# A change to a kernel

A Trainium2 kernel in raw Bass. Each change is traced through the code before it is run; then its result is given, and at the end why.

## The inputs

The reference program's inputs, by name, type and shape:

~~~text
x: float32 [4, 1024, 256]
ctx_1024: float32 [4, 77, 256]
L0_xattn_Wq: float32 [256, 1024]
L0_xattn_bq: float32 [1024]
L0_xattn_Wk: float32 [256, 1024]
L0_xattn_bk: float32 [1024]
L0_xattn_Wv: float32 [256, 1024]
L0_xattn_bv: float32 [1024]
L0_xattn_Wo: float32 [1024, 256]
L0_xattn_bo: float32 [256]
L0_xattn_gamma: float32 [256]
L0_xattn_beta: float32 [256]
L0_ffn_Wg: float32 [256, 32]
L0_ffn_W1: float32 [32, 256, 128]
L0_ffn_W2: float32 [32, 128, 256]
L0_ffn_W3: float32 [32, 256, 128]
L0_ffn_Ws1: float32 [256, 256]
L0_ffn_Ws2: float32 [256, 256]
L0_ffn_Ws3: float32 [256, 256]
~~~

## The kernel

This version passes the check below. Parts that the changes do not touch are left out, as marked.

~~~python
import itertools
from contextlib import ExitStack
import concourse.bass as bass
from concourse import mybir
F32 = mybir.dt.float32
BF16 = mybir.dt.bfloat16
U8 = mybir.dt.uint8
I32 = mybir.dt.int32
U32 = mybir.dt.uint32
ALU = mybir.AluOpType
ACT = mybir.ActivationFunctionType
AX = mybir.AxisListType.X
P = 128
BANK = 512
# ... lines 15 to 17 left out
def attention_moe_kernel(nc, x, ctx, Wq, bq, Wk, bk, Wv, bv, Wo, bo, gamma, beta,
                         Wg, W1, W2, W3, Ws1, Ws2, Ws3, out):
    B, S, D = x.shape
    SK = ctx.shape[1]
# ... lines 22 to 24 left out
    E, _, H = W1.shape
    HS = Ws1.shape[1]
    TOPK = 4
    EPS_LN, EPS_ATT = 1e-5, 1e-3
    T = B * S
# ... lines 30 to 35 left out
    HB = BANK // SK
    SB = -(-NH // HB)
    TG = 4
    GT = TG * P
    NT = T // P
    NG = NT // TG
    CAP = 4 * T * TOPK // E
    REG = CAP + P
    DUMMY = E * REG
    FILLER = DUMMY + P
    TRASH = FILLER + P
    ROW = D + 2 * E
    Y_AT, W_AT = D, D + E
    NX = 8
    BLOCKS = -(-((T * TOPK + E * (P - 1)) // P) // NX) * NX
# ... lines 51 to 55 left out
    YPAIRS = TOPK * T
# ... lines 57 to 62 left out
    assert YPAIRS == NT * GT and NG == 2 * B and KC == 2 and HS == 2 * P and H == P and SB == 3 and BLOCKS <= 2 * P and TG * D == E * E and P % E == 0 and E & (E - 1) == 0
    xt = x.rearrange("b s d -> (b s) d")
    ot = out.rearrange("b s d -> (b s) d")
    lists = nc.dram_tensor("expert_lists", [TRASH + P, ROW], F32, kind="Internal").ap()
    xn2T_d = nc.dram_tensor("xn2T_d", [NG, P, KC * GT], F32, kind="Internal").ap()
    x2_d = nc.dram_tensor("x2_d", [T, D], F32, kind="Internal").ap()
    y_d = nc.dram_tensor("y_d", [YROWS, D], F32, kind="Internal").ap()
    with ExitStack() as stack:
        def sb(name, shape, dt=F32, scope=stack):
            return scope.enter_context(nc.sbuf_tensor(name, shape, dt))
# ... lines 73 to 79 left out
        A = avo[:, :, 0:KC * HK].rearrange("p b (k n) -> p k b n", k=KC)
        VO = avo[:, :, KC * HK:AVO].rearrange("p b (c n) -> p b c n", c=CK)
        MIDDLE = (a_at + (B - 1) * AVO) // EW
        wq_sb = big[:, 0:KC * HD].rearrange("p (k n) -> p k n", k=KC)
        xs = [big[:, KC * HD:KC * HD + TG * D].rearrange("p (t d) -> p t d", t=TG)]
        assert KC * HD + TG * D <= a_at and a_at + B * AVO <= E * EW
# ... lines 86 to 92 stand in the diff
        block_i = sb("block_i", [P, 2])
        block_m = sb("block_m", [P, 2], I32)
        block_e = sb("block_e", [P, 2], I32)
        ln1 = sb("ln1", [P, NT, 2])
        ln1g = sb("ln1g", [P, 2, TG, 2])
        wg = sb("wg", [P, KC, E])
# ... lines 99 to 103 left out
        filler = sb("filler", [P, ROW])
        dummy_rows = sb("dummy_rows", [P, ROW])
        pair = sb("pair", [P, TG, TOPK])
        before_sum = sb("before_sum", [P, 2, E], BF16)
# ... lines 108 to 139 left out
        sg = sm[:, 0, 0:KC * GT].rearrange("p (k n) -> p k n", k=KC)
        sh = sm[:, 1, 0:KC * GT].rearrange("p (k n) -> p k n", k=KC)
# ... lines 142 to 153 left out
        p1 = ExitStack()
        xnT = sb("xnT", [P, 2, KC, P], scope=p1)
        nmax = sb("nmax", [P, 2, NH], scope=p1)
        ssum = sb("ssum", [P, 2, NH], scope=p1)
        sinv = sb("sinv", [P, 2, NH], scope=p1)
        res = sb("res", [P, TG, D], scope=p1)
        scaled = sb("scaled", [P, TG, D], scope=p1)
        xres = sb("xres", [P, 2, TG, D], scope=p1)
        x2 = sb("x2", [P, 2, TG, D], scope=p1)
        rows = sb("rows", [P, 2, TG, ROW], scope=p1)
        xn2T = sb("xn2T", [P, KC, GT], scope=p1)
        st2 = sb("st2", [P, TG, 6], scope=p1)
        mv2 = sb("mv2", [P, TG, 2], scope=p1)
        nw2 = sb("nw2", [P, 4, TG], scope=p1)
        st3 = sb("st3", [P, TG, 6], scope=p1)
        mv3 = sb("mv3", [P, TG, 2], scope=p1)
        nw3 = sb("nw3", [P, 4, TG], scope=p1)
        nmr3 = sb("nmr3", [P, TG], scope=p1)
        logits = sb("logits", [P, TG, E], scope=p1)
        lmax = sb("lmax", [P, TG], scope=p1)
# ... lines 174 to 191 stand in the diff
        nupto = scaled[:, :, :].rearrange("p t d -> p (t d)").rearrange("p (e f) -> p e f", e=E)
        p1.close()
        xblk = sb("xblk", [P, NX, ROW])
        xbT = sb("xbT", [P, 2, KC, P])
        eg = sb("eg", [P, 2, P])
        eh = sb("eh", [P, NH4, P])
# ... lines 198 to 201 left out
        final_at = RING * TOPK * TG * D
        gate_at = final_at + RING * TG * D
        assert gate_at + 2 * KC * GT <= E * EW
        ysum = big[:, 0:final_at].rearrange("p (i t k d) -> p i t k d", i=RING, k=TOPK, t=TG)
        final = big[:, final_at:gate_at].rearrange("p (i t d) -> p i t d", i=RING, t=TG)
        sg_end = big[:, gate_at:gate_at + KC * GT].rearrange("p (k n) -> p k n", k=KC)
        sh_end = [x.rearrange("p (k n) -> p k n", k=KC)
                  for x in (big[:, gate_at + KC * GT:gate_at + 2 * KC * GT], early[:, 1, :, :].rearrange(as_k))]
# ... lines 210 to 217 left out
        def head_scores(h0, h1):
            at = h0 // HB * BANK + h0 % HB * SK
            return scores_ps[:, at:at + (h1 - h0) * SK]
        s = {n: sem(n) for n in """consts_raw consts upto_raw upto_ready
            ld_ctx ld_bias ld_wq ld_wk ld_wk2 ld_wv ld_wo ld_bc ld_small weights ld_base zeroed filled dummy_filled
            p0_psum p0_act p0_dve bo_h_ready bq_ready voT_padded wq_shift_ready wq_shifted
            ln1_stats ln1_aggr ln1_step ln1_ready ln1g_ready pad_ready
            xn_ready xt_psum xnT_sbuf scores_psum nmax_ready exped inverted probs_ready
# ... lines 226 to 233 stand in the diff
            ysum_step""".split()}
        ld_xs = [sem(f"ld_xs{i}") for i in range(NXS)]
        ld_xin = [sem(f"ld_xin{t}") for t in range(TG)]
        ld_xres = [sem(f"ld_xres{p}") for p in range(2)]
        lists_ready = [sem(f"lists_ready{p}") for p in range(2)]
        x2_stored = [sem(f"x2_stored{p}") for p in range(2)]
# ... lines 240 to 247 left out
        def wait(eng, name, n):
            if not isinstance(n, int) or n > 0:
                eng.wait_ge(s[name] if isinstance(name, str) else name, n)
        def counter(eng, name, first, by):
            due = eng.alloc_register(f"due_{name}")
            eng.reg_mov(due, first)
            def wait_due(n):
                if isinstance(n, int):
                    wait(eng, name, n)
                else:
                    eng.wait_ge(s[name], due)
                    eng.reg_add(due, due, by)
            return wait_due
        def ago(j, p, d):
            return j + (p - d) // 2, (p - d) % 2
        def live(j, p):
            return not isinstance(j, int) or 0 <= 2 * j + p < NG
        def tile_ago(j, p, t, d):
            return (*ago(j, p, -((t - d) // TG)), (t - d) % TG)
        def num(j, p, t=None):
            return j * 2 + p if t is None else j * (2 * TG) + (p * TG + t)
        def wrap(n, size):
            return n % size
        def phase1(eng, step, first=1):
# ... lines 272 to 276 left out
            with eng.Fori(first, NG // 2) as j:
# ... lines 278 to 283 left out
        def turns(eng, stages, order, n, load_turn=None):
# ... lines 285 to 292 left out
            with eng.Fori(1, BLOCKS // n) as i:
                turn(i, range(n), lambda q, lag: False)
            turn(BLOCKS // n, range(LAG), lambda q, lag: q >= lag)
        def packed_table(eng, name, row, n):
            assert n // PACK % 2 == 0
            regs = [eng.alloc_register(f"{name}{k}") for k in range(2)]
            def load_turn(i):
                values = {0: eng.snap(regs[0], min_val=0, max_val=2 ** 31 - 1)} if not isinstance(i, int) or i else {}
                def of_block(q):
                    w, byte = (q + PACK) // PACK, (q + PACK) % PACK
                    if w not in values:
                        eng.reg_load([regs[w % 2]], tabp[row:row + 1, bass.ds(i * (n // PACK) + w, 1)])
                        values[w] = eng.snap(regs[w % 2], min_val=0, max_val=2 ** 31 - 1)
# ... lines 306 to 335 left out
        def p0_moved(eng, *qs):
            for e in ("act", "dve"):
                last = max((moved_by[e].index(q) for q in qs if mover[q] == e), default=None)
                if last is not None:
                    eng.wait_ge(s["p0_" + e], last + 1)
        def p0_bank(q):
            return bank(banks[q])
        def phase0_over(eng):
            eng.wait_ge(s["ln1_ready"], 1)
            eng.wait_ge(s["p0_act"], len(moved_by["act"]))
            eng.wait_ge(s["p0_dve"], len(moved_by["dve"]))
        def phase1_over(eng):
            for p in range(2):
# ... lines 349 to 355 stand in the diff
            regs = [eng.alloc_register(f"fill{parts[0][0]}_{k}") for k in range(max(e1 - e0 for e0, e1 in parts))]
            for e0, e1 in parts:
                eng.reg_load(regs[:e1 - e0], fill_at[0:1, e0:e1])
                for r in regs[:e1 - e0]:
                    at = eng.snap(r, min_val=0, max_val=DUMMY - P)
                    eng.dma_start(lists[bass.ds(at, P), :].rearrange("(a b) n -> a (b n)", a=16),
                                  lists[FILLER:FILLER + P, :].rearrange("(a b) n -> a (b n)", a=16)
                                  ).then_inc(s["filled"], 16)
        sums_upto = list(itertools.accumulate(TOPK if g < MID else TOPK - 1 for g in range(NG)))
        def summed(eng, g):
            if g < MID:
                eng.wait_ge(s["ysum_step"], sums_upto[g])
            else:
                eng.wait_ge(s["z_added"], 2 * (g + 1))
# ... lines 370 to 373 left out
        def _(sp):
            def load_w(w_sb, w, name):
                sp.dma_start(w_sb, w.rearrange("(k p) n -> p k n", p=P)).then_inc(s[name], 16)
            def load_xs(g):
                if g >= NXS:
                    sp.wait_ge(s["ln1_stats"], (g - NXS + 1) * TG)
                sp.dma_start(xs[g % NXS], xt[g * GT:(g + 1) * GT, :].rearrange("(t p) d -> p t d", p=P)
# ... lines 381 to 406 left out
            def load_experts(e0, e1, name):
                for k in range(KC):
                    for i, w in enumerate((W1, W3)):
                        at = (2 * k + i) * H
                        sp.dma_start(ew[:, e0:e1, at:at + H], w[e0:e1, k * P:(k + 1) * P, :].rearrange("e p n -> p e n")
# ... lines 412 to 416 left out
            def step(j, p, t):
# ... lines 418 to 422 left out
                jn, pn = ago(j, p, -1)
# ... lines 424 to 426 left out
                if live(j, p):
                    sp.dma_start(y_d[bass.ds(num(j, p, t) * GT, GT), :].rearrange("(p r) d -> p r d", p=P),
                                 zero[:, :].unsqueeze(1).to_broadcast([P, TG, D])).then_inc(s["zeroed"], 16)
                if t == 2 and live(j, p):
                    wait(sp, "x2_ready", num(*ago(j, p, 1)) * TG)
                    sp.dma_start(xres[:, p, :, :], xt[bass.ds(num(j, p) * GT, GT), :]
                                 .rearrange("(t p) d -> p t d", p=P)).then_inc(ld_xres[p], 16)
                if t == 3 and live(*ago(j, p, 1)):
                    jh, ph = ago(j, p, 1)
                    wait(sp, "x2_ready", (num(jh, ph) + 1) * TG)
                    sp.dma_start(x2_d[bass.ds(num(jh, ph) * GT, GT), :].rearrange("(t p) d -> p t d", p=P),
                                 x2[:, ph, :, :]).then_inc(x2_stored[ph], 16)
                if t == 1 and live(*ago(j, p, 2)):
                    jh, ph = ago(j, p, 2)
# ... lines 441 to 455 left out
            def load_x2g(g):
                sp.dma_start(x2g[g], x2_d[g * GT:(g + 1) * GT, :].rearrange("(p t) d -> p t d", p=P)
# ... lines 458 to 469 left out
            def store_base(g):
                wait(sp, "z_added", (g + 1) * 2)
                sp.dma_start(x2_d[g * GT:(g + 1) * GT, :].rearrange("(p t) d -> p t d", p=P), x2g[g]
# ... lines 473 to 496 left out
            def load_turn(i):
# ... lines 498 to 501 left out
                for q in range(NX):
                    at = sp.snap(first_row[q], min_val=0, max_val=DUMMY)
                    wait(sp, "eo_ready", (i - 1) * NX + (q + 1))
                    sp.dma_start(xblk[:, q, :], lists[bass.ds(at, P), :]).then_inc(ld_x[q], 16)
# ... lines 506 to 512 left out
            with sp.Fori(2, NG + 2) as i:
                load_turn(i)
                sp.dma_start(base[:, bass.ds((i - 2) * TG, TG), :], x2_d[bass.ds((i - 2) * GT, GT), :]
# ... lines 516 to 525 left out
            def load_y(g):
                if g >= RING:
                    summed(sp, g - RING)
                sp.dma_start(ysum[:, g % RING, :, :, :], y_d[g * GT * TOPK:(g + 1) * GT * TOPK, :]
                             .rearrange("(p t k) d -> p t k d", t=TG, k=TOPK)).then_inc(ld_y[g % RING], 16)
            def store_final(g):
                summed(sp, g)
                sp.dma_start(ot[g * GT:(g + 1) * GT, :].rearrange("(p t) d -> p t d", p=P), final[:, g % RING, :, :]
# ... lines 534 to 543 left out
        def _(pool):
            kw = dict(allow_small_or_imprecise_dtypes=True)
            raw = [pool.memset(ident[:, :], 0.0),
# ... lines 547 to 549 left out
                   pool.memset(before_sum[:, :, :], 0.0),
                   pool.iota(iota_e[:, :], [[1, E]], base=0, channel_multiplier=0, **kw),
# ... lines 552 to 556 left out
                   pool.iota(pair[:, :, :], [[P * TOPK, TG], [1, TOPK]], base=0, channel_multiplier=TOPK, **kw),
# ... lines 558 to 561 left out
            for rows_sb, at in ((filler, YPAIRS), (dummy_rows, YPAIRS + E * P)):
                pool.iota(rows_sb[:, Y_AT:W_AT], [[P, E]], base=at, channel_multiplier=1, **kw).then_inc(s["consts_raw"], 1)
# ... lines 564 to 567 left out
            pool.wait_ge(s["consts_raw"], len(raw) + 4)
            pool.memset(zero[:, :], 0.0).then_inc(s["consts"], 1)
            def mark_upto():
                phase0_over(pool)
                pool.memset(upto[:, :, :], 1.0).then_inc(s["upto_raw"], 1)
                pool.wait_ge(s["upto_raw"], 1)
# ... lines 574 to 580 stand in the diff
                    pool.indirect_dma_start(
                        out=lists, out_offset=bass.IndirectOffsetOnAxis(ap=slot[:, ph, tt, k:k + 1], axis=0),
                        in_=rows[:, ph, tt, :], in_offset=None).then_inc(lists_ready[ph], 16)
            def step(j, p, t):
                if isinstance(j, int) and num(j, p, t) == TG:
# ... lines 586 to 596 stand in the diff
                    pool.tensor_tensor(e3, e3, sinv[:, t % 2, :].unsqueeze(2).to_broadcast([P, NH, SK]), ALU.mult
                                       ).then_inc(s["probs_ready"], 1)
                if t == 0 and live(*ago(j, p, 1)):
                    jx, px = ago(j, p, 1)
                    wait(pool, ld_xres[px], (jx + 1) * 16)
                    pool.tensor_tensor(xres[:, px, :, :], xres[:, px, :, :],
# ... lines 603 to 609 stand in the diff
            outputs_due = counter(pool, "eo_ready", NX + 1, 1)
            def scatter_block(i, q):
                wait(pool, "yrow_ready", i * NX + (q + 1))
                outputs_due(i * NX + (q + 1))
                pool.indirect_dma_start(
                    out=y_d, out_offset=bass.IndirectOffsetOnAxis(ap=yrow[:, q:q + 1], axis=0),
# ... lines 616 to 621 left out
        def p0_copy(eng, dst, src, bias=None):
            if eng == "act":
# ... lines 624 to 628 left out
            return nc.vector.tensor_scalar(dst, src, bias, None, ALU.add)
# ... lines 630 to 655 left out
        def _(act):
# ... lines 657 to 677 left out
            def take_pos(jr, pr):
                g = num(jr, pr)
                wait(act, "slot_e_ready", g)
                wait(act, "prefix_psum", g + 1)
                nc.scalar.activation(pos[:, :, :].rearrange("p t e -> p (t e)"), m_ps[:, 0:TG * E], ACT.Copy
                                     ).then_inc(s["pos_sbuf"], 1)
# ... lines 684 to 689 left out
            def exp_logits(jr, pr):
                wait(act, "lshifted", num(jr, pr) + 1)
                nc.scalar.activation(lexp[:, :, :], lexp[:, :, :], ACT.Exp).then_inc(s["lexped"], 1)
            def make_rows(jr, pr, tiles):
                for tt in tiles:
                    wait(act, lists_ready[pr], jr * (16 * TG * TOPK))
                    wait(act, "nmr3_ready", num(jr, pr) + 1)
                    nc.scalar.activation(rows[:, pr, tt, 0:D], x2[:, pr, tt, :], ACT.Identity,
                                         scale=nw3[:, 2, tt:tt + 1], bias=nmr3[:, tt:tt + 1]
                                         ).then_inc(s["rows_ready"], 1)
# ... lines 700 to 722 left out
            for q in moved_by["act"]:
# ... lines 724 to 734 left out
                for t, at in enumerate(exps_at):
                    if q in at:
                        c = at.index(q)
# ... lines 738 to 745 left out
            def step(j, p, t):
                if isinstance(j, int) and 0 <= num(j, p, t) < 2:
                    return
                g1, g2 = ago(j, p, 1), ago(j, p, 2)
# ... lines 750 to 752 left out
                if t == 3 and live(*g2):
                    take_pos(*g2)
                if t == 0 and live(*g2):
                    move_xn2T(*g2, 0)
                if live(j, p):
                    move_xnT(jn, pn, tn)
                if t == 1 and live(*g2):
                    exp_logits(*g2)
                if live(j, p):
                    exp_scores(j, p, t)
                if t == 3 and live(*g1):
                    make_rows(*g1, (0, 1))
# ... lines 765 to 768 left out
                if t == 0 and live(*g2):
                    take_logits(*g2)
                if t == 3 and live(*g1):
                    make_rows(*g1, (2, 3))
# ... lines 773 to 783 left out
            last_group = NG // 2 - 1, 1
            shared_silu(1, 1)
            make_rows(*last_group, range(TG))
            move_xn2T(*last_group, 0)
            move_xn2T(*last_group, 1, o_ps)
            wait(act, "inverted", NT)
            nc.scalar.activation(ssum[:, 0, 0:1], zero[:, 0:1], ACT.Exp)
            take_logits(*last_group)
            exp_logits(*last_group)
            take_pos(*last_group)
# ... lines 794 to 811 left out
            def move_eo(b, q, e):
# ... lines 813 to 815 left out
                nc.scalar.activation(eo[:, x, :], bank(6 + q % 2)[:, 0:D], ACT.Copy,
                                     scale=xblk[:, x, bass.ds(e + W_AT, 1)]).then_inc(s["eo_ready"], 1)
# ... lines 818 to 822 left out
        def rsqrt(dve, name, base, var, eps, w):
            def after(i):
                dve.wait_ge(s[name], base + i)
            nc.vector.tensor_scalar(w[:, 0, :], var, eps, None, ALU.add).then_inc(s[name], 1)
# ... lines 827 to 830 left out
            nc.vector.tensor_scalar(w[:, 2, :].bitcast(I32), w[:, 1, :].bitcast(I32), -1.0, float(RSQRT_SEED),
                                    ALU.mult, ALU.add).then_inc(s[name], 1)
            for k in range(NEWTON):
                after(3 + 3 * k)
                nc.vector.tensor_tensor(w[:, 3, :], w[:, 2, :], w[:, 2, :], ALU.mult).then_inc(s[name], 1)
                after(4 + 3 * k)
                nc.vector.scalar_tensor_tensor(w[:, 1, :], w[:, 3, :], -0.5, w[:, 0, :], ALU.mult, ALU.mult
                                               ).then_inc(s[name], 1)
                after(5 + 3 * k)
                nc.vector.scalar_tensor_tensor(w[:, 2, :], w[:, 1, :], 1.5, w[:, 2, :], ALU.add, ALU.mult
                                               ).then_inc(s[name], 1)
        @block.vector
        def _(dve):
# ... lines 844 to 850 left out
            def shift_wq():
                dve.wait_ge(s["p0_act"], moved_by["act"].index(("wq", HP - 1)) + 1)
                dve.wait_ge(s["bq_ready"], 1)
                nc.vector.scalar_tensor_tensor(wq_shift[:, :], wq_sum[:, :], -1.0 / D, bq_d[:, :], ALU.mult, ALU.add
                                               ).then_inc(s["wq_shift_ready"], 1)
                dve.wait_ge(s["wq_shift_ready"], 1)
                for j in range(HP):
                    nc.vector.tensor_scalar(wqT[:, j, :], wqT[:, j, :], wq_shift[:, j:j + 1], None, ALU.add
                                            ).then_inc(s["wq_shifted"], 1)
            nc.vector.memset(voT[:, :, HK:HKP], 0.0).then_inc(s["voT_padded"], 1)
            def norm1(half):
# ... lines 862 to 870 left out
                nc.vector.scalar_tensor_tensor(w[:, 3, :], mean, -1.0, w[:, 2, :], ALU.mult, ALU.mult
                                               ).then_inc(s["ln1_step"], 1)
                dve.wait_ge(s["ln1_step"], done + RSQRT_OPS + 2)
                nc.vector.tensor_scalar(of_half[:, :, 1], w[:, 3, :], 1.0, None, ALU.add).then_inc(s["ln1_ready"], 1)
            def group_ln1(j, p):
# ... lines 876 to 878 left out
                nc.vector.tensor_scalar(ln1g[:, p, :, :], ln1[:, bass.ds(wrap(num(j, p), NG) * TG, TG), :], 1.0, None, ALU.mult
                                        ).then_inc(s["ln1g_ready"], 1)
            def maxima(j, p, t):
                n = num(j, p, t)
                wait(dve, "exped", (n - 1) * SB)
                for i, (h0, h1) in enumerate(((0, 2 * HB), (2 * HB, NH))):
# ... lines 885 to 889 left out
                    nc.vector.tensor_reduce(mx.rearrange("p (b h) -> p b h", b=2) if i == 0 else mx, sc, AX, ALU.max,
# ... lines 891 to 898 left out
            for q in products:
                if q == ("k", 1):
                    p0_moved(dve, ("bias",))
                    nc.vector.tensor_scalar(bq_d[:, :], biasT[:, 0:HP], 1.0 / D, None, ALU.mult
                                            ).then_inc(s["bq_ready"], 1)
                    nc.vector.tensor_scalar(bo_h[:, :], biasT[:, 3 * HP:NB], 1.0 / NH, None, ALU.mult
# ... lines 905 to 931 left out
            res_stats_due = counter(dve, "res_stats", 4 * TG, TG)
            x2_stats_due = counter(dve, "x2_stats", 4 * TG, TG)
            probs_due = counter(dve, "prob_ready", 3, 1)
            tops_due = counter(dve, "top_ready", 3 * TG, TG)
# ... lines 936 to 940 left out
            def second_center(jh, ph):
                g = num(jh, ph)
                for t in range(TG):
                    wait(dve, "mv2_ready", g * TG + (t + 1))
                    wait(dve, "x2_ready", (g - 1) * TG + (t + 1))
                    nc.vector.scalar_tensor_tensor(scaled[:, t, :], res[:, t, :], mv2[:, t, 0:1], gamma_b[:, :],
                                                   ALU.subtract, ALU.mult).then_inc(s["scaled_ready"], 1)
            def second_scale(jh, ph):
                g = num(jh, ph)
                wait(dve, "mv2_ready", (g + 1) * TG)
                rsqrt(dve, "ln2_step", g * RSQRT_OPS, mv2[:, :, 1], EPS_ATT, nw2)
            def residual(jh, ph):
# ... lines 953 to 955 left out
                for t in range(TG):
                    wait(dve, "scaled_ready", g * TG + (t + 1))
                    wait(dve, x2_stored[ph], jh * 16)
                    wait(dve, "rows_ready", (g - 1) * TG)
                    nc.vector.scalar_tensor_tensor(x2[:, ph, t, :], scaled[:, t, :], nw2[:, 2, t:t + 1],
                                                   xres[:, ph, t, :], ALU.mult, ALU.add).then_inc(s["x2_ready"], 1)
# ... lines 962 to 969 left out
            def third_scale(jh, ph):
                g = num(jh, ph)
                wait(dve, "rows_ready", g * TG)
# ... lines 973 to 975 left out
                nc.vector.scalar_tensor_tensor(nmr3[:, :], mv3[:, :, 0], -1.0, nw3[:, 2, :], ALU.mult, ALU.mult
                                               ).then_inc(s["nmr3_ready"], 1)
            def over_e(a):
                return a.unsqueeze(2).to_broadcast([P, TG, E])
            def shift_logits(jh, ph):
                g = num(jh, ph)
                wait(dve, "logits_sbuf", g + 1)
                nc.vector.tensor_reduce(lmax[:, :], logits[:, :, :], AX, ALU.max).then_inc(s["lmax_ready"], 1)
                wait(dve, "lmax_ready", g + 1)
                nc.vector.tensor_tensor(lexp[:, :, :], logits[:, :, :], over_e(lmax[:, :]), ALU.subtract
                                        ).then_inc(s["lshifted"], 1)
            def choose(jh, ph):
                g = num(jh, ph)
                wait(dve, "lexped", g + 1)
                nc.vector.tensor_reduce(lsum[:, :], lexp[:, :, :], AX, ALU.add).then_inc(s["lsum_ready"], 1)
# ... lines 991 to 998 stand in the diff
                tops_due((g + 1) * TG)
                for t in range(TG):
                    nc.vector.max_index(topi[:, t, :], top[:, t, :], prob[:, t, :]).then_inc(s["topi_ready"], 1)
            def mark(jh, ph):
                g = num(jh, ph)
# ... lines 1004 to 1054 stand in the diff
                                        ).then_inc(s["picked_ready"], 1)
                wait(dve, "picked_ready", g + 1)
                nc.vector.tensor_reduce(slotf[:, :, :], picked[:, :, :, :], AX, ALU.add).then_inc(s["slotf_ready"], 1)
                wait(dve, "slotf_ready", g + 1)
                nc.vector.tensor_scalar(slot[:, ph, :, :], slotf[:, :, :], trash_p[:, 0:1], None, ALU.add
# ... lines 1060 to 1066 stand in the diff
                    shift_logits(*g2)
                if live(j, p):
                    maxima(j, p, t)
                if isinstance(j, int) and num(j, p) == 0:
                    stats1(NXS + 2 * (t - 2))
# ... lines 1072 to 1080 stand in the diff
                    choose(*g2)
                    mark(*g2)
                if t == 2 and live(*g1):
                    second_center(*g1)
                    second_scale(*g1)
# ... lines 1086 to 1093 stand in the diff
                    wait(dve, "scaled_ready", m + 1 - TG)
                    wait(dve, "out_psum", m + 1)
                    nc.vector.tensor_tensor(res[:, tm, :], o_ps[:, 0:D], xn[:, tm, :], ALU.add
                                            ).then_inc(s["res_ready"], 1)
                    wait(dve, "res_ready", m + 1)
                    nc.vector.bn_stats(st2[:, tm, :], res[:, tm, :]).then_inc(s["res_stats"], 1)
                if t == 0 and live(*g2):
                    g = num(*g2)
                    wait(dve, "xn2T_stored", g * 16)
                    wait(dve, "xn2T_psum", g * 2 + 2)
                    nc.vector.tensor_copy(xn2T[:, :, 2 * P:4 * P], m_ps.rearrange("p (k n) -> p k n", k=KC)
# ... lines 1105 to 1110 stand in the diff
                    third_norm(*g1)
            phase1(dve, step, 2)
            drain(step, 0, 1)
            def shared_gate(g, c):
                wait(dve, "z_psum", (g if g <= MID else g - 1) * 2)
                wait(dve, "s_silu", g * 2 + (c + 1))
                sg_in, sh_out = (sg, sh) if g < MID else (sg_end, sh_end[g % 2])
                nc.vector.tensor_tensor(sh_out[:, c, :], sg_in[:, c, :], bank(2 + c), ALU.mult).then_inc(s["s_gated"], 1)
            def add_shared(g):
                wait(dve, ld_x2g[g % 2], 32 if g != 1 else 16)
                for half in range(2):
                    wait(dve, "z_psum", g * 2 + (half + 1))
# ... lines 1123 to 1136 stand in the diff
            shared_gate(1, 0)
            add_shared(0)
            shared_gate(1, 1)
# ... lines 1140 to 1146 stand in the diff
                tab_ops[0] += 1
                dve.wait_ge(s["tab_step"], tab_ops[0])
# ... lines 1149 to 1156 stand in the diff
            tab_op(nc.vector.memset(tabp[:, :], 0))
            tab_op(nc.vector.tensor_scalar(nblk_i[:, 0, :], count[:, :], float(P - 1), None, ALU.add))
            tab_op(nc.vector.tensor_scalar(nblk_i[:, 1, :], nblk_i[:, 0, :], P.bit_length() - 1, None,
                                           ALU.logical_shift_right))
            tab_op(nc.vector.tensor_copy(nblk[:, :], nblk_i[:, 1, :]))
            dve.wait_ge(s["upto_ready"], 1)
            tab_op(nc.vector.tensor_tensor(nupto[:, :, :], upto[:, :, :],
                                           nblk[:, :].unsqueeze(1).to_broadcast([P, E, E]), ALU.mult))
            tab_op(nc.vector.tensor_reduce(blocks_upto[:, :], nupto[:, :, :], AX, ALU.add))
            shared_gate(3, 0)
            tab_op(nc.vector.tensor_tensor(past[:, :, :], blocks_upto[:, :].unsqueeze(1).to_broadcast([P, 2, E]),
                                           block_i[:, :].unsqueeze(2).to_broadcast([P, 2, E]), ALU.is_le))
            tab_op(nc.vector.tensor_tensor(pastn[:, :, :], past[:, :, :],
                                           nblk[:, :].unsqueeze(1).to_broadcast([P, 2, E]), ALU.mult))
            expert, first, at, row, row1, past_end, turn_e, turned = (tabw[:, i, :] for i in range(8))
            tab_op(nc.vector.tensor_reduce(expert, past[:, :, :], AX, ALU.add))
            tab_op(nc.vector.tensor_reduce(first, pastn[:, :, :], AX, ALU.add))
            tab_op(nc.vector.tensor_tensor(at, block_i[:, :], first, ALU.subtract))
            tab_op(nc.vector.tensor_scalar(row, expert, float(REG), None, ALU.mult))
            tab_op(nc.vector.scalar_tensor_tensor(row1, at, float(P), row, ALU.mult, ALU.add))
            tab_op(nc.vector.tensor_scalar(tabf[:, :, 0], row1, float(DUMMY), None, ALU.min))
            tab_op(nc.vector.tensor_scalar(tabf[:, :, 1], expert, float(E - 1), None, ALU.min))
            tab_op(nc.vector.tensor_scalar(past_end, expert, float(E), None, ALU.is_ge))
            tab_op(nc.vector.tensor_scalar(block_e[:, :], block_m[:, :], E - 1, None, ALU.bitwise_and))
            tab_op(nc.vector.tensor_copy(turn_e, block_e[:, :]))
            tab_op(nc.vector.tensor_tensor(turned, past_end, turn_e, ALU.mult))
# ... lines 1183 to 1192 left out
            def move_block(b, q, e):
# ... lines 1194 to 1202 left out
                nc.vector.tensor_copy(yrow[:, x:x + 1], xblk[:, x, bass.ds(e + Y_AT, 1)]).then_inc(s["yrow_ready"], 1)
            def gate(b, q, _):
                wait(dve, "eo_psum", b + (1 - NH4))
                wait(dve, "eg_ready", b + 1)
                nc.vector.tensor_tensor(eh[:, q % NH4, :], eg[:, q % 2, :], bank(2 + q % 2)[:, P:2 * P], ALU.mult
                                        ).then_inc(s["eh_ready"], 1)
            turns(dve, {0: move_block, AT_UP: gate}, (0, AT_UP), NX, packed_table(dve, "of_w3", 2, NX))
            def sum_group(g):
                p = g % RING
                terms = [base[:, g * TG:(g + 1) * TG, :]] if g < MID else []
                terms += [ysum[:, p, :, k, :] for k in range(TOPK)]
                wait(dve, ld_y[p], (g // RING + 1) * 16)
                so_far, done = terms[0], sums_upto[g] - len(terms) + 1
                for n, term in enumerate(terms[1:]):
# ... lines 1217 to 1222 left out
                    nc.vector.tensor_tensor(out_sb, term, so_far, ALU.add).then_inc(s["ysum_step"], 1)
                    so_far = out_sb
                if g >= MID:
                    wait(dve, "ysum_step", sums_upto[g])
                    wait(dve, stored[p], g // RING * 16)
                    for half in range(2):
                        wait(dve, "z_psum", g * 2 + (half + 1))
                        nc.vector.tensor_tensor(final[:, p, 2 * half:2 * half + 2, :],
                                                bank(z_bank(g) + half).rearrange("p (t d) -> p t d", t=2),
                                                so_far[:, 2 * half:2 * half + 2, :], ALU.add).then_inc(s["z_added"], 1)
# ... lines 1233 to 1250 left out
        def _(pe):
# ... lines 1252 to 1345 left out
            def transpose_rows(jr, pr, half, ps=m_ps):
                for tt in range(2):
                    for k in range(KC):
                        last = transpose(ps[:, (k * 2 + tt) * P:(k * 2 + tt + 1) * P],
                                         rows[:, pr, half * 2 + tt, k * P:(k + 1) * P])
# ... lines 1351 to 1356 left out
            def step(j, p, t):
# ... lines 1358 to 1362 left out
                jh, ph = ago(j, p, 1)
                j2, p2 = ago(j, p, 2)
                if t == 2 and live(j2, p2):
                    wait(pe, "earlier_ready", num(j2, p2))
                    wait(pe, "logits_sbuf", num(j2, p2) + 1)
                    wait(pe, "mask_ready", num(j2, p2) + 1)
                    for tt in range(TG):
                        counts = m_ps[:, tt * E:(tt + 1) * E]
                        mm(counts, before[:, :], mask[:, tt, :], start=True, stop=False)
                        for earlier in range(tt):
                            mm(counts, onesb[:, :], mask[:, earlier, :], start=False, stop=False)
                        last = mm(counts, onesb[:, :], before_sum[:, p2, :], start=False, stop=True)
                    last.then_inc(s["prefix_psum"], 1)
                if t == 0 and live(j2, p2):
                    wait(pe, "pos_sbuf", num(j2, p2))
                    wait(pe, "rows_ready", num(j2, p2) * TG + 2)
                    transpose_rows(j2, p2, 0)
# ... lines 1380 to 1394 left out
                if t == 0 and live(j2, p2):
                    wait(pe, "xn2T_sbuf", num(j2, p2) * 2 + 1)
                    wait(pe, "rows_ready", num(j2, p2) * TG + 4)
                    transpose_rows(j2, p2, 1)
                if live(jm, pm):
                    transpose_probs(jm, pm, tm)
                if t == 0 and live(j2, p2):
                    wait(pe, "xn2T_sbuf", num(j2, p2) * 2 + 2)
# ... lines 1403 to 1438 left out
            def last_rows():
                wait(pe, "pos_sbuf", NG - 1)
                wait(pe, "rows_ready", (NG - 1) * TG + 2)
                transpose_rows(NG // 2 - 1, 1, 0)
                wait(pe, "res_ready", NT)
                wait(pe, "rows_ready", NG * TG)
# ... lines 1445 to 1460 left out
            pe.wait_ge(s["earlier_ready"], NG)
            mm(o_ps[:, 0:E], onesb[:, :], before_sum[:, NG % 2, :], start=True, stop=True
# ... lines 1463 to 1532 left out
~~~

## The check

Each version is built for the chip and then run in the instruction-level simulator with its race detector on. The run must end, and the outputs must be finite and agree with the reference within bounds. A version can fail by a data race, a semaphore race, a deadlock, NaN or inf, wrong values, a read of memory that it has not written, or a refusal by the build. The simulator fills memory that was never written with NaN and refuses most reads of bytes that still belong to an earlier tile.

## Change 1, to the kernel above

~~~diff
--- before.py
+++ after.py
@@ -86,7 +86,7 @@
         ident = sb("ident", [P, P])
         before = sb("before", [P, P], BF16)
         onesb = sb("onesb", [P, P], BF16)
-        iota_e = sb("iota_e", [P, E])
+        iota_e = sb("iota_e", [P, E], BF16)
         region = sb("region", [P, E])
         region0 = sb("region0", [P, E])
         trash_p = sb("trash_p", [P, 1])
@@ -174,18 +174,19 @@
         lsum = sb("lsum", [P, TG], scope=p1)
         linv = sb("linv", [P, TG], scope=p1)
         lexp = sb("lexp", [P, TG, E], scope=p1)
-        prob = sb("prob", [P, TG, E], scope=p1)
         top = sb("top", [P, TG, 8], scope=p1)
         topi = sb("topi", [P, TG, 8], U32, scope=p1)
-        topf = sb("topf", [P, TG, TOPK], scope=p1)
-        onehot = sb("onehot", [P, TG, TOPK, E], scope=p1)
+        topf = sb("topf", [P, TG, TOPK], BF16, scope=p1)
+        onehot = sb("onehot", [P, TG, TOPK, E], BF16, scope=p1)
+        mask2 = sb("mask2", [P, TG, 2, E], BF16, scope=p1)
         mask = sb("mask", [P, TG, E], BF16, scope=p1)
-        gsum = sb("gsum", [P, E], scope=p1)
+        gsum2 = sb("gsum2", [P, 2, E], BF16, scope=p1)
+        gsum = sb("gsum", [P, E], BF16, scope=p1)
+        choice2 = sb("choice2", [P, TG, E], BF16, scope=p1)
+        choice = sb("choice", [P, TG, E], BF16, scope=p1)
         pos = sb("pos", [P, TG, E], scope=p1)
-        valid = sb("valid", [P, TG, E], scope=p1)
         base_e = sb("base_e", [P, TG, E], scope=p1)
         slot_e = sb("slot_e", [P, TG, E], scope=p1)
-        pairs_e = sb("pairs_e", [P, TG, TOPK, E], scope=p1)
         picked = sb("picked", [P, TG, TOPK, E], scope=p1)
         slotf = sb("slotf", [P, TG, TOPK], scope=p1)
         slot = sb("slot", [P, 2, TG, TOPK], U32, scope=p1)
@@ -226,8 +227,8 @@
             pt_psum pT_sbuf out_psum res_ready res_stats mv2_ready scaled_ready ln2_step xb_ready x2_ready
             x2_stats mv3_ready ln3_step nmr3_ready rows_ready xn2T_psum xn2T_sbuf xn2T_stored
             logits_psum logits_sbuf lmax_ready lshifted lexped lsum_ready linv_ready prob_ready top_ready topi_ready
-            topf_ready onehot_ready mask_ready gsum_ready earlier_ready prefix_psum pos_sbuf valid_ready base_ready
-            slot_e_ready picked_ready slotf_ready slot_ready pairs_e_ready rows_of_y_ready pair_ready weights_ready
+            topf_ready onehot_ready mask2_ready mask_ready gsum2_ready gsum_ready earlier_ready prefix_psum pos_sbuf base_ready
+            slot_e_ready picked_ready slotf_ready slot_ready choice2_ready choice_ready rows_of_y_ready pair_ready
             count_psum tab_step fill_ready tab_psum tab_ready
             s_psum s_silu s_gated z_psum z_added
             xbT_psum xbT_sbuf eh_psum eg_ready eh_ready w1_ready w3_ready yrow_ready eo_psum eo_ready
@@ -349,7 +350,7 @@
                 eng.wait_ge(lists_ready[p], 16 * TG * TOPK * NG // 2)
                 eng.wait_ge(x2_stored[p], 16 * NG // 2)
             eng.wait_ge(s["xn2T_stored"], 16 * NG)
-            eng.wait_ge(s["weights_ready"], NG)
+            eng.wait_ge(s["prob_ready"], NG)
             eng.wait_ge(s["xnT_sbuf"], NT + 1)
         SP_FILLS, ACT_FILLS = 21, 26
         def fill_lists(eng, parts):
@@ -574,7 +575,7 @@
                 pool.affine_select(out=upto[:, :, :], in_=upto[:, :, :], compare_op=ALU.is_ge, fill=0.0, base=0,
                                    pattern=[[1, E], [-1, E]], channel_multiplier=0).then_inc(s["upto_ready"], 1)
                 pool.wait_ge(s["ld_bc"], 32)
-            slots_due = counter(pool, "slot_ready", 2, 1)
+            slots_due = counter(pool, "slot_ready", 3, 1)
             def scatter_rows(jh, ph, first, last):
                 for i in range(first, last):
                     tt, k = i // TOPK, i % TOPK
@@ -586,11 +587,7 @@
                     mark_upto()
                 jh, ph = ago(j, p, 3)
                 if t == 0 and live(jh, ph):
-                    wait(pool, "rows_ready", (num(jh, ph) + 1) * TG)
-                    wait(pool, "rows_of_y_ready", num(jh, ph) + 1)
-                    wait(pool, "weights_ready", num(jh, ph) + 1)
-                    slots_due(num(jh, ph) + 1)
-                    scatter_rows(jh, ph, 0, 6 if live(j, p) else 1)
+                    scatter_rows(jh, ph, 4, 7 if live(j, p) else 5)
                 if live(j, p):
                     wait(pool, "inverted", num(j, p, t) + 1)
                     e3 = sm[:, t % 2, 0:HK].rearrange("p (h k) -> p h k", h=NH)
@@ -603,7 +600,14 @@
                                        beta_b[:, :].unsqueeze(1).to_broadcast([P, TG, D]), ALU.add
                                        ).then_inc(s["xb_ready"], 1)
                 if t < 3 and live(jh, ph):
-                    scatter_rows(jh, ph, *((6 if live(j, p) else 1, 9), (9, 13), (13, 16))[t])
+                    scatter_rows(jh, ph, *((7 if live(j, p) else 5, 8), (8, 12), (12, 16))[t])
+                j2, p2 = ago(j, p, 2)
+                if t == 3 and live(j2, p2):
+                    wait(pool, "rows_ready", (num(j2, p2) + 1) * TG)
+                    wait(pool, "rows_of_y_ready", num(j2, p2) + 1)
+                    wait(pool, "prob_ready", num(j2, p2) + 1)
+                    slots_due(num(j2, p2) + 1)
+                    scatter_rows(j2, p2, 0, 4)
             phase1(pool, step, 2)
             drain(step, 0, 2 * TG + 2)
             pool.wait_ge(s["zeroed"], 16 * NT)
@@ -991,8 +995,9 @@
                 wait(dve, "lsum_ready", g + 1)
                 nc.vector.reciprocal(linv[:, :], lsum[:, :]).then_inc(s["linv_ready"], 1)
                 wait(dve, "linv_ready", g + 1)
-                nc.vector.tensor_tensor(prob[:, :, :], lexp[:, :, :], over_e(linv[:, :]), ALU.mult
-                                        ).then_inc(s["prob_ready"], 1)
+                wait(dve, lists_ready[ph], jh * (16 * TG * TOPK))
+                prob = rows[:, ph, :, W_AT:ROW]
+                nc.vector.tensor_tensor(prob, lexp[:, :, :], over_e(linv[:, :]), ALU.mult).then_inc(s["prob_ready"], 1)
                 probs_due(g + 1)
                 for t in range(TG):
                     nc.vector.max(top[:, t, :], prob[:, t, :]).then_inc(s["top_ready"], 1)
@@ -1004,51 +1009,52 @@
                 wait(dve, "topi_ready", (g + 1) * TG)
                 nc.vector.tensor_copy(topf[:, :, :], topi[:, :, 0:TOPK]).then_inc(s["topf_ready"], 1)
                 wait(dve, "topf_ready", g + 1)
-                nc.vector.tensor_tensor(onehot[:, :, :, :].rearrange("p t k e -> p (t k) e"),
-                                        iota_e[:, :].unsqueeze(1).to_broadcast([P, TG * TOPK, E]),
-                                        topf[:, :, :].rearrange("p t k -> p (t k)").unsqueeze(2)
-                                        .to_broadcast([P, TG * TOPK, E]), ALU.is_equal).then_inc(s["onehot_ready"], 1)
-                wait(dve, "onehot_ready", g + 1)
-                with nc.allow_low_precision(reason="sums of at most one 1"):
-                    nc.vector.tensor_reduce(mask[:, :, :], onehot[:, :, :, :].rearrange("p t k e -> p t e k"), AX,
-                                            ALU.add).then_inc(s["mask_ready"], 1)
-                wait(dve, "mask_ready", g + 1)
-                wait(dve, "prefix_psum", g)
-                nc.vector.tensor_reduce(gsum[:, :], mask[:, :, :].rearrange("p t e -> p e t"), AX, ALU.add
-                                        ).then_inc(s["gsum_ready"], 1)
-                wait(dve, "gsum_ready", g + 1)
-                nc.vector.tensor_tensor(before_sum[:, 1 - ph, :], before_sum[:, ph, :], gsum[:, :], ALU.add
-                                        ).then_inc(s["earlier_ready"], 1)
-            def label_pairs(jh, ph):
-                g = num(jh, ph)
-                wait(dve, "pair_ready", g)
-                nc.vector.tensor_tensor(pairs_e[:, :, :, :].rearrange("p t k e -> p (t k) e"),
-                                        onehot[:, :, :, :].rearrange("p t k e -> p (t k) e"),
-                                        pair[:, :, :].rearrange("p t k -> p (t k)").unsqueeze(2)
-                                        .to_broadcast([P, TG * TOPK, E]), ALU.mult).then_inc(s["pairs_e_ready"], 1)
-                wait(dve, "pairs_e_ready", g + 1)
-                nc.vector.tensor_scalar(pair[:, :, :], pair[:, :, :], float(GT * TOPK), None, ALU.add).then_inc(s["pair_ready"], 1)
+                with nc.allow_low_precision(reason="whole numbers below 256"):
+                    nc.vector.tensor_tensor(onehot[:, :, :, :].rearrange("p t k e -> p (t k) e"),
+                                            iota_e[:, :].unsqueeze(1).to_broadcast([P, TG * TOPK, E]),
+                                            topf[:, :, :].rearrange("p t k -> p (t k)").unsqueeze(2)
+                                            .to_broadcast([P, TG * TOPK, E]), ALU.is_equal).then_inc(s["onehot_ready"], 1)
+                    wait(dve, "onehot_ready", g + 1)
+                    nc.vector.tensor_tensor(mask2[:, :, :, :], onehot[:, :, 0:2, :], onehot[:, :, 2:4, :], ALU.add
+                                            ).then_inc(s["mask2_ready"], 1)
+                    wait(dve, "mask2_ready", g + 1)
+                    wait(dve, "prefix_psum", g)
+                    nc.vector.tensor_tensor(mask[:, :, :], mask2[:, :, 0, :], mask2[:, :, 1, :], ALU.add
+                                            ).then_inc(s["mask_ready"], 1)
+                    wait(dve, "mask_ready", g + 1)
+                    nc.vector.tensor_tensor(gsum2[:, :, :], mask[:, 0:2, :], mask[:, 2:4, :], ALU.add
+                                            ).then_inc(s["gsum2_ready"], 1)
+                    wait(dve, "gsum2_ready", g + 1)
+                    nc.vector.tensor_tensor(gsum[:, :], gsum2[:, 0, :], gsum2[:, 1, :], ALU.add
+                                            ).then_inc(s["gsum_ready"], 1)
+                    wait(dve, "gsum_ready", g + 1)
+                    nc.vector.tensor_tensor(before_sum[:, 1 - ph, :], before_sum[:, ph, :], gsum[:, :], ALU.add
+                                            ).then_inc(s["earlier_ready"], 1)
             def label_rows(jh, ph):
                 g = num(jh, ph)
-                wait(dve, "pairs_e_ready", g + 1)
+                with nc.allow_low_precision(reason="whole numbers below 256"):
+                    wait(dve, "onehot_ready", g + 1)
+                    nc.vector.scalar_tensor_tensor(choice2[:, :, :], onehot[:, :, 2, :], 2.0, onehot[:, :, 1, :],
+                                                   ALU.mult, ALU.add).then_inc(s["choice2_ready"], 1)
+                    wait(dve, "choice2_ready", g + 1)
+                    nc.vector.scalar_tensor_tensor(choice[:, :, :], onehot[:, :, 3, :], 3.0, choice2[:, :, :],
+                                                   ALU.mult, ALU.add).then_inc(s["choice_ready"], 1)
+                wait(dve, "choice_ready", g + 1)
+                wait(dve, "pair_ready", g)
                 wait(dve, lists_ready[ph], jh * (16 * TG * TOPK))
-                with nc.allow_low_precision(reason="whole numbers, sums of one of them and zeros"):
-                    nc.vector.tensor_reduce(rows[:, ph, :, Y_AT:W_AT],
-                                            pairs_e[:, :, :, :].rearrange("p t k e -> p t e k"), AX, ALU.add
-                                            ).then_inc(s["rows_of_y_ready"], 1)
-                nc.vector.tensor_tensor(rows[:, ph, :, W_AT:ROW], prob[:, :, :], mask[:, :, :], ALU.mult
-                                        ).then_inc(s["weights_ready"], 1)
+                nc.vector.tensor_tensor(rows[:, ph, :, Y_AT:W_AT], choice[:, :, :], over_e(pair[:, :, 0]), ALU.add
+                                        ).then_inc(s["rows_of_y_ready"], 1)
+                wait(dve, "rows_of_y_ready", g + 1)
+                nc.vector.tensor_scalar(pair[:, :, :], pair[:, :, :], float(GT * TOPK), None, ALU.add).then_inc(s["pair_ready"], 1)
             def place(jh, ph):
                 g = num(jh, ph)
                 wait(dve, "pos_sbuf", g + 1)
-                nc.vector.tensor_scalar(valid[:, :, :], pos[:, :, :], float(CAP), None, ALU.is_lt
-                                        ).then_inc(s["valid_ready"], 1)
                 nc.vector.tensor_tensor(base_e[:, :, :], pos[:, :, :],
                                         region[:, :].unsqueeze(1).to_broadcast([P, TG, E]), ALU.add
                                         ).then_inc(s["base_ready"], 1)
                 wait(dve, "base_ready", g + 1)
-                nc.vector.tensor_tensor(slot_e[:, :, :], base_e[:, :, :], valid[:, :, :], ALU.mult
-                                        ).then_inc(s["slot_e_ready"], 1)
+                nc.vector.scalar_tensor_tensor(slot_e[:, :, :], pos[:, :, :], float(CAP), base_e[:, :, :], ALU.is_lt, ALU.mult
+                                               ).then_inc(s["slot_e_ready"], 1)
                 wait(dve, "slot_e_ready", g + 1)
                 nc.vector.tensor_tensor(picked[:, :, :, :], onehot[:, :, :, :],
                                         slot_e[:, :, :].unsqueeze(2).to_broadcast([P, TG, TOPK, E]), ALU.mult
@@ -1060,7 +1066,7 @@
                                         ).then_inc(s["slot_ready"], 1)
             def step(j, p, t):
                 n = num(j, p, t)
-                g1, g2, g3 = (ago(j, p, d) for d in (1, 2, 3))
+                g1, g2 = (ago(j, p, d) for d in (1, 2))
                 if isinstance(j, int) and 0 <= n < 2:
                     return
                 if t == 1 and live(*g2):
@@ -1072,9 +1078,6 @@
                     stats1(NXS + 2 * (t - 2) + 1)
                 if isinstance(j, int) and n == TG:
                     norm1(1)
-                if t == 0 and live(*g3):
-                    label_rows(*g3)
-                    place(*g3)
                 if t == 1 and live(*ago(j, p, -1)) and live(j, p):
                     group_ln1(*ago(j, p, -1))
                 if t == 1 and live(*g2):
@@ -1086,8 +1089,8 @@
                     residual(*g1)
                 if t == 3 and live(*g1):
                     third_scale(*g1)
-                if t == 3 and live(*g2):
-                    label_pairs(*g2)
+                if t == 3 and live(*g2) or t == 1 and live(*g2) and not live(j, p):
+                    label_rows(*g2)
                 jm, pm, tm = tile_ago(j, p, t, 2)
                 if live(jm, pm):
                     m = num(jm, pm, tm)
@@ -1105,6 +1108,8 @@
                                           ).then_inc(s["xn2T_sbuf"], 1)
                 if live(j, p):
                     invert(j, p, t)
+                if t == 3 and live(*g2):
+                    place(*g2)
                 if t == 1 and live(*g1):
                     second_norm(*g1)
                 if t == 2 and live(*g1):
@@ -1123,14 +1128,12 @@
                     to = x2g[g][:, 2 * half:2 * half + 2, :].rearrange("p t d -> p (t d)")
                     nc.vector.tensor_tensor(to, to, bank(4 + half), ALU.add).then_inc(s["z_added"], 1)
             before_last, last_group = (NG // 2 - 1, 0), (NG // 2 - 1, 1)
-            label_pairs(*before_last)
-            label_rows(*before_last)
             dve.wait_ge(s["pt_psum"], NT * 3)
+            second_center(*last_group)
+            place(*before_last)
             shared_gate(0, 0)
-            place(*before_last)
+            second_scale(*last_group)
             shared_gate(0, 1)
-            second_center(*last_group)
-            second_scale(*last_group)
             residual(*last_group)
             third_norm(*last_group)
             third_scale(*last_group)
@@ -1140,7 +1143,8 @@
             shift_logits(*last_group)
             choose(*last_group)
             mark(*last_group)
-            label_pairs(*last_group)
+            label_rows(*last_group)
+            place(*last_group)
             tab_ops = [0]
             def tab_op(ins):
                 ins.then_inc(s["tab_step"], 1)
@@ -1149,8 +1153,6 @@
             dve.wait_ge(s["count_psum"], 1)
             tab_op(nc.vector.tensor_scalar(count[:, :], o_ps[:, 0:E], float(CAP), None, ALU.min))
             nc.vector.tensor_tensor(fill_at[:, :], count[:, :], region0[:, :], ALU.add).then_inc(s["fill_ready"], 1)
-            label_rows(*last_group)
-            place(*last_group)
             shared_gate(2, 0)
             shared_gate(2, 1)
             add_shared(1)
~~~

### Trace

1. Hunks in order.
 - `iota_e` becomes BF16.
 - `prob`, `valid` and `pairs_e` go. `topf`, `onehot` and `gsum` become BF16. `mask2`, `gsum2`, `choice2` and `choice` are added.
 - Semaphores: `valid_ready`, `pairs_e_ready` and `weights_ready` go; `mask2_ready`, `gsum2_ready`, `choice2_ready` and `choice_ready` come.
 - `phase1_over` waits on `prob_ready`.
 - Pool: `slots_due` starts at 3. Scatters 0 to 3 move to t==3, two groups back.
 - `choose` writes probabilities into `rows[:, ph, :, W_AT:ROW]`.
 - `mark` sums by adds. `label_pairs` is folded into `label_rows`. `place` fuses the compare.
 - DVE step and tail are reordered.

2. Sizes. `TG * D == E * E`, KC=2 and P=128 give D=256, E=32. The removed fp32 tiles are 512+512+2048 bytes and `onehot` halves from 2048. The additions are 512 (`mask2`), 128 (`gsum2`), 256 and 256. Space shrinks. The count of semaphores rises by one; the full list is left out, so nothing is claimed there.

3. BF16 exactness. `iota_e` and `topf` hold 0..31, `onehot` and `mask` hold 0 or 1, `choice` holds 0..3, `gsum` at most 4. `before_sum` was already BF16 and grows to at most NT; `BLOCKS <= 2 * P` keeps NT below 64. All are exact. Low-precision outputs of the adds are inside `allow_low_precision`. Pool's iota into BF16 carries `allow_small_or_imprecise_dtypes`. Left-out users of `iota_e` cannot be checked.

4. Is the y row the same? Before: the sum over k of `onehot*pair[p,t,k]`, with `pair` = 512t + 4p + k + 2048g. Now: `choice` = 1·onehot1 + 2·onehot2 + 3·onehot3, plus `pair[:, :, 0]` = 512t + 4p + 2048g. For an expert chosen as k=2 both give +2. For unchosen experts the value differs (it was 0), but `yrow` reads column `e + Y_AT` of a row lying in expert e's list, so only chosen columns are used.

5. Weights without the mask: `move_eo` takes `xblk[:, x, e + W_AT]`, again e's own list, where the old factor was 1. Filler and dummy rows are separate tiles. A row over CAP goes to trash as before: `(pos < CAP) * base_e` is 0 there. Equal.

6. Does `choose(g)` overwrite W columns still being scattered? Parity ph was last scattered for g-2. The wait is `lists_ready[ph], jh * 256`; each group adds 16 scatters of 16 = 256, so all jh earlier groups have landed. DMA completion at the full count is what the Trainium skill requires in its DMA page. Pool issues the last scatters of g-2 at group g+1, t==2, while `choose(g)` stands at group g+2, t==1. No cycle. `max` and `max_index` read that slice after `probs_due` and `top_ready`.

7. Same-engine hazards. The Vector page warns that DVE order alone does not make a read after write safe. In `mark`: onehot, mask2, mask, gsum2, gsum and before_sum each have a wait on the preceding semaphore. In `label_rows`: choice2 then choice then rows_of_y, each waited; the `pair` update waits `rows_of_y_ready`, and the next read waits `pair_ready, g`. In `place`, the fused op reads `base_e` after `base_ready`. `pos` is overwritten only after `slot_e_ready >= g`, and that increment now belongs to the op that reads it last.

8. PE against `mask` and `before_sum`: `wait(dve, "prefix_psum", g)` precedes the write of `mask`, and `before_sum[1-ph]` was last read by prefix g-1, which that wait covers. `mask2` is not read by PE. `onehot` is rewritten by `mark(g+1)` at group g+3, t==1, after `place(g)` waited `picked_ready`.

9. Pool's counter. First loop trip j=2, p=0, t==3: j2 is group 2, needing `slot_ready` 3; the register starts at 3. Next p=1: group 3, needing 4. One call per group, so the start 3 is right. Groups 0 and 1 use integers at groups 2 and 3.

10. Scatter ranges. Live: 0–4 at t==3, then 4–7, 7–8, 8–12, 12–16. Drained: 0–4, 4–5, 5–8, 8–12, 12–16. Each of 16 once. The old drain had to reach NG+2, t==2 to finish the last group, so its bound `2 * TG + 2` is inclusive; the last group's 0–4 falls at NG+1, t==3, inside it.

11. Does DVE label each group once? In the loop, t==3. Drain bound 1 is inclusive by the same reading, giving t=0 and 1 of group NG. There `t == 1 and live(*g2) and not live(j, p)` labels NG-2, after `choose` and `mark` in that step. `place(*before_last)` and both calls for the last group follow in the tail. Before group 0, `g2` is not live. Each once.

12. Cycle at t==3? DVE `place(g)` waits `pos_sbuf` g+1. ACT does `take_pos` first at t==3, waiting `slot_e_ready` g (the previous group's place) and `prefix_psum` g+1, which PE does at t==2 after `mark` at t==1. DVE reaches `place` after `invert`, so ACT's exp and Pool's multiply for t==3 are not held by it. Pool's scatter comes after its own t==3 multiply and waits on `place`, which does not wait on Pool's later work. Closed.

13. Does `slot[:, ph]` get overwritten while g-2's scatter reads it? `place(g)` follows `label_rows(g)` on DVE, whose `lists_ready[ph]` wait covers g-2. In the tail the same order holds: before_last is labelled in the drain, last just before its place.

14. Tail order. `second_center(*last_group)` needs mv2 from `second_norm` in drain t==1 and x2 of the group before; both precede. `place(*before_last)` now stands before `shared_gate(0, 0)`. Could PE or ACT need `s_gated` 1 first? The relevant tail lines of PE are left out. It formerly stood before `shared_gate(0, 1)`, so only a wait on the first gate could matter. `place(*last_group)` now precedes count and `fill_ready`; ACT shows `take_pos(*last_group)` directly after `exp_logits`, with nothing waiting on `fill_ready` between. PE's prefix for the last group is left out; no printed wait closes a cycle.

15. `phase1_over`: `lists_ready` totals imply slot, rows_of_y and prob of all groups, since Pool waits on them before scattering. Dropping `weights_ready` loses no access, as its write is gone. `nupto` aliases `scaled`, which precedes the resized tiles of `p1`, so its offset within `p1` holds.

16. Weighing. No printed line yields a fault. The riskiest new access is the early write of probabilities into `rows`, closed by `wait(dve, lists_ready[ph], jh * (16 * TG * TOPK))`. The remaining doubt is the tail order against left-out PE lines. The forecast is a pass.

Verdict before the run: it passes the check (chance of passing: 85 in 100).

### Result

The version passed the check. It also gave the right result on a Trainium2 chip.

## Why change 1 passed

A near version failed with a data race:

~~~text
RaceCondition: Single-core race (core 0)
WRITE(slot) without proper synchronization with prior op READ(slot) that updates lists_ready0 to 272, but this WRITE only waited on lists_ready0 >= 256.
Prior Instruction I-1459 :  PL DMACopy out=[dt.float32@expert_lists_set:[[320, 70016], [1, 320]]] in=[dt.float32@rows_set:[[2560, 128], [1, 320]], dt.uint32@slot_set:[[32, 128], [1, 1]], R[Pool_last_index_1457]] queue=qPoolDynamic mode=Copy oob_is_err=True cce_op=AluOpType.bypass single_packet=False ant_dge_precooked=False  update:S[lists_ready0]+=16
[cut]
~~~

From that version to this one:

~~~diff
--- before.py
+++ after.py
@@ -576,5 +576,5 @@
                                    pattern=[[1, E], [-1, E]], channel_multiplier=0).then_inc(s["upto_ready"], 1)
                 pool.wait_ge(s["ld_bc"], 32)
-            slots_due = counter(pool, "slot_ready", 2, 1)
+            slots_due = counter(pool, "slot_ready", 3, 1)
             def scatter_rows(jh, ph, first, last):
                 for i in range(first, last):
~~~

The easiest place to break is Pool's gate on `slot`. The change moves scatters 0 to 3 of a group from `ago(j, p, 3)` at `t == 0` to `ago(j, p, 2)` at `t == 3`. Pool's loop is `phase1(pool, step, 2)`, so its first `slots_due` in the loop was for group 4 - 3 = 1, needing `slot_ready` 2. Now it is for group 4 - 2 = 2, needing 3. The register ignores its argument inside the loop, so `counter(pool, "slot_ready", 3, 1)` alone keeps the gate right; it then rises by 1 per group.

With 2, group 2's scatter waits only for group 1's `place`. It can read `slot[:, 0]` before `place` writes group 2's values. The message fits. Group 0's 16 scatters bring `lists_ready0` to 256, and the read that brings it to 272 is the first scatter of group 2. The write is likely group 2's `place`, behind `wait(dve, lists_ready[ph], jh * (16 * TG * TOPK))` with jh = 1, exactly 256. That wait covers group 0 only. Group 2's own read must be held behind the write by `slot_ready` 3.

The deciding rule comes from the message: a write to `slot` must be ordered with the DMA's read. The code supplies the counts.

The trace in hindsight. The forecast was right. Step 9 decided it: it computed group 2 at the first loop trip and matched `slot_ready` 3 to the register's start, the very value the near version has wrong. Step 13 closed the other direction, `slot` against the scatters of the group two back. Steps 10 and 11 took the drain bounds as inclusive from use, since `drain` is left out. Step 14 rested on left-out PE lines; the pass settles that no deadlock arises there. Steps 2 and 3 left open the semaphore total and the unseen users of `iota_e`; the build and the right values settle both. Step 16 named the early write into `rows` as the riskiest access, while the near run broke at the `slot` gate.

To carry over. When a consumer's work moves to an earlier group lag inside a loop whose wait value sits in a self-advancing register, recompute the register's first value from the first loop trip, because the argument passed at the call has no effect there.
